# A change to a kernel

A Trainium2 kernel in Tile. Each change is traced through the code before it is run; then its result is given, and at the end why.

## The inputs

From the reference program:

~~~python
kernel_name = 'mk_gnn_ffn_d1_gnn_r16_0cce89'
~~~

The reference program's inputs, by name, type and shape:

~~~text
x: float32 [3125, 256]
src: int32 [103125]
dst: int32 [103125]
edge_weight1: float32 [103125, 1]
L0_gnn_mW1: float32 [513, 256]
L0_gnn_mb1: float32 [256]
L0_gnn_ln_g: float32 [256]
L0_gnn_ln_b: float32 [256]
L0_gnn_mW2: float32 [256, 256]
L0_gnn_mb2: float32 [256]
L0_gnn_uW1: float32 [512, 256]
L0_gnn_ub1: float32 [256]
L0_gnn_uW2: float32 [256, 256]
L0_gnn_ub2: float32 [256]
L0_ffn_attention_mask: float32 [8, 1, 1, 256]
L0_ffn_wr: float32 [256, 1]
L0_ffn_br: float32 [1]
L0_ffn_w1: float32 [256, 1024]
L0_ffn_b1: float32 [1024]
L0_ffn_w2: float32 [1024, 256]
L0_ffn_b2: float32 [256]
~~~

## The kernel

This version passes the check below.

~~~python
from contextlib import ExitStack
import concourse.bass as bass
import concourse.tile as tile
from concourse import mybir
from concourse._compat import with_exitstack
F32 = mybir.dt.float32
F16 = mybir.dt.float16
I16 = mybir.dt.int16
I32 = mybir.dt.int32
AF = mybir.ActivationFunctionType
ALU = mybir.AluOpType
PSUM = bass.MemoryType.PSUM
DRAM = bass.MemoryType.DRAM
N, D, E = 3125, 256, 103125
EPS = 1e-5
KK = 1561
NBN, NB = 62, 51
CAP = 17
BT = [CAP] * 50 + [8]
TILES = [(k, t) for k in range(NB) for t in range(BT[k])]
NT = len(TILES)
LN, EC = 125, 825
SC, NS = 30, 28
ROUNDS = [(0, 14), (14, 28)]
RUN, JR = 4, 1024
CAPR = CAP * 128 // RUN
MAINR = NT * 128 // RUN
SPILLR = NS * JR
DUMP = MAINR + SPILLR
NROWS = DUMP + NS * JR
MAGIC = 12582912.0
DOFF = 1562
class Kit:
    pass
def rsqrt_steps(nc, v, u, r):
    V = nc.vector
    c = 1 - 2.2e-4
    return [
        lambda: V.tensor_scalar(u.bitcast(I32), v.bitcast(I32), 0.5, float(0x1FBB4F2E - 2 * (1 << 23)),
                                op0=ALU.mult, op1=ALU.add),
        lambda: V.reciprocal(r, u),
        lambda: V.scalar_tensor_tensor(r, v, c / 16, r, op0=ALU.mult, op1=ALU.mult),
        lambda: V.scalar_tensor_tensor(u, u, c, r, op0=ALU.mult, op1=ALU.add),
        lambda: V.reciprocal(r, u),
        lambda: V.scalar_tensor_tensor(r, v, 4.0 / 16, r, op0=ALU.mult, op1=ALU.mult),
        lambda: V.tensor_add(u, u, r),
        lambda: V.reciprocal(r, u),
    ]
def rsqrt(nc, pool, v, P, n, nm):
    u = pool.tile([P, n], F32, name=nm + "u")
    r = pool.tile([P, n], F32, name=nm + "r")
    for f in rsqrt_steps(nc, v, u, r):
        f()
    return r
def iota(nc, t, pattern, base, cm):
    nc.gpsimd.iota(t, pattern=pattern, base=base, channel_multiplier=cm, allow_small_or_imprecise_dtypes=True)
def constants(tc, g, cp):
    nc = tc.nc
    V = nc.vector
    ia = cp.tile([128, 128], I32, name="ia")
    nc.gpsimd.iota(ia, pattern=[[1, 128]], base=0, channel_multiplier=-1)
    g.ia = ia
    g.idf = cp.tile([128, 128], F32, name="idf")
    V.tensor_scalar(g.idf, ia, 0.0, None, op0=ALU.is_equal)
    g.idh = cp.tile([128, 128], F16, name="idh")
    V.tensor_copy(g.idh, g.idf)
    g.iota1 = cp.tile([128, 64], F16, name="iota1")
    iota(nc, g.iota1, [[1, 64]], 1, 0)
    V.memset(g.iota1[:, NBN:], -1.0)
    pr = cp.tile([128, 2], F32, name="pr")
    iota(nc, pr[:, 0:1], [[0, 1]], 1, 1)
    g.pid = cp.tile([128, 1], F32, name="pid")
    V.tensor_scalar(pr[:, 1:2], pr[:, 0:1], 64.5, -64.0, op0=ALU.is_gt, op1=ALU.mult)
    V.tensor_add(pr[:, 0:1], pr[:, 0:1], pr[:, 1:2])
    V.tensor_scalar(pr[:, 1:2], pr[:, 0:1], NBN + 0.5, -100.0, op0=ALU.is_gt, op1=ALU.mult)
    V.tensor_add(g.pid, pr[:, 0:1], pr[:, 1:2])
def w2_prep(tc, g, cp, mW2, mb2, ln_g, ln_b):
    nc = tc.nc
    V = nc.vector
    with tc.tile_pool(name="w2p", bufs=1) as p, tc.tile_pool(name="w2ps", bufs=1, space=PSUM) as ps:
        w = p.tile([128, 2, 256], F32, name="w2w")
        nc.sync.dma_start(w, mW2.rearrange("(c p) n -> p c n", p=128))
        gb = p.tile([128, 2, 2], F32, name="w2g")
        nc.scalar.dma_start(gb[:, :, 0], ln_g.rearrange("(c p) -> p c", p=128))
        nc.scalar.dma_start(gb[:, :, 1], ln_b.rearrange("(c p) -> p c", p=128))
        b2 = p.tile([1, 256], F32, name="w2b")
        nc.scalar.dma_start(b2, mb2[None, :])
        d = p.tile([128, 2, 1], F32, name="w2l")
        V.tensor_sub(d, gb[:, :, 1:2], gb[:, :, 0:1])
        lb = p.tile([128, 2, 128], F32, name="w2lb")
        V.tensor_copy(lb, d.to_broadcast([128, 2, 128]))
        on = p.tile([1, 128], F32, name="w2on")
        V.memset(on, 1.0)
        u = ps.tile([128, 256], F32, name="w2u")
        for c in range(2):
            nc.tensor.matmul(u, lb[:, c, :], w[:, c, :], start=(c == 0), stop=False)
        nc.tensor.matmul(u, on, b2, start=False, stop=True)
        us = p.tile([128, 256], F32, name="w2us")
        V.tensor_scalar(us, u, 1.0 / 256, None, op0=ALU.mult)
        ws = p.tile([128, 2, 256], F32, name="w2s")
        for c in range(2):
            V.scalar_tensor_tensor(ws[:, c, :], w[:, c, :], gb[:, c, 0:1], us, op0=ALU.mult, op1=ALU.add)
        g.W2h = cp.tile([128, 2, 256], F16, name="W2h")
        g.W2l = cp.tile([128, 2, 256], F16, name="W2l")
        V.tensor_copy(g.W2h, ws)
        V.tensor_sub(g.W2l, ws, g.W2h)
def node_prologue(tc, g, cp, ex, x, mW1, mb1, ub2, Bd, xhd):
    nc = tc.nc
    V = nc.vector
    P = lambda n, b, **kw: ex.enter_context(tc.tile_pool(name=n, bufs=b, **kw))
    c1 = P("npc", 1)
    p = P("np", 2)
    ps = P("nps", 1, space=PSUM)
    W = c1.tile([128, 4, 256], F32, name="W1")
    nc.sync.dma_start(W, mW1[0:512].rearrange("(c p) n -> p c n", p=128))
    r2 = c1.tile([2, 256], F32, name="r2")
    nc.scalar.dma_start(r2[0:1], mb1[None, :])
    nc.scalar.dma_start(r2[1:2], mW1[512:513])
    ub = c1.tile([125, 256], F32, name="ub2")
    nc.scalar.dma_start(ub, bass.AP(tensor=ub2.tensor, offset=ub2.offset, ap=[[0, 125], [1, 256]]))
    ii = c1.tile([2, 64], I32, name="l2i")
    nc.gpsimd.iota(ii, pattern=[[1, 64]], base=0, channel_multiplier=-NBN)
    l2 = c1.tile([2, 64], F32, name="l2")
    la = c1.tile([2, 64], F32, name="l2a")
    V.tensor_scalar(l2, ii, 0.0, None, op0=ALU.is_ge)
    V.tensor_scalar(la, ii, float(NBN), None, op0=ALU.is_lt)
    V.tensor_mul(l2, l2, la)
    nid = c1.tile([128, 64], F16, name="nid")
    V.tensor_scalar(nid[64:128], g.ia[64:128, 64:128], 0.0, -1.0, op0=ALU.is_equal, op1=ALU.mult)
    def bin_rows(k):
        n = min(NBN, N - k * NBN)
        ap = ps.tile([128, 256], F32, name="apt")
        for o in (0, 64):
            nc.tensor.matmul(ap[o:o + 64], l2, r2, start=True, stop=True)
        for c in range(2):
            for o in (0, 64):
                nc.tensor.matmul(ap[o:o + n], g.hT[:, c, k * NBN:k * NBN + n], W[:, c, :], start=False, stop=True,
                                 skip_group_check=True)
        nc.scalar.copy(g.T[:, k, :], ap)
        nc.tensor.matmul(ap[64:128], nid[64:128], g.T[64:128, k, :], start=False, stop=True, skip_group_check=True)
        nc.scalar.copy(g.T[64:128, k, :], ap[64:128])
    k = 0
    for t in range(25):
        j = t % 3
        if j == 0:
            n = min(3, 25 - t)
            xa = p.tile([125, 3, 256], F32, name="xa", bufs=1)
            nc.sync.dma_start(xa[:, :n], x.rearrange("(t p) d -> p t d", p=125)[:, t:t + n])
            st = p.tile([125, 3, 2], F32, name="nst")
            v = p.tile([125, 3], F32, name="nv")
            nb = p.tile([125, 3], F32, name="nnb")
            for i in range(n):
                s6 = p.tile([125, 6], F32, name="s6")
                V.bn_stats(s6, xa[:, i])
                V.bn_aggr(st[:, i], s6)
            V.tensor_scalar(v[:, :n], st[:, :n, 1], EPS, None, op0=ALU.add)
            r = rsqrt(nc, p, v[:, :n], 125, n, "nr")
            V.scalar_tensor_tensor(nb[:, :n], st[:, :n, 0], -1.0, r, op0=ALU.mult, op1=ALU.mult)
        h = p.tile([125, 256], F32, name="h")
        nc.scalar.activation(h, xa[:, j], AF.Identity, bias=nb[:, j:j + 1], scale=r[:, j:j + 1])
        xh = p.tile([125, 256], F32, name="xh", bufs=1)
        nc.gpsimd.tensor_add(xh, h, xa[:, j])
        nc.gpsimd.tensor_add(xh, xh, ub)
        nc.sync.dma_start(xhd[t * 125:(t + 1) * 125], xh)
        tp = ps.tile([128, 2, 125], F32, name="tp")
        for c in range(2):
            nc.tensor.transpose(tp[:, c, :], h[:, c * 128:(c + 1) * 128], g.idf[:125, :125])
        nc.scalar.copy(g.hT[:, :, t * 125:(t + 1) * 125], tp)
        bp = ps.tile([125, 256], F32, name="bp")
        for c in range(2):
            nc.tensor.matmul(bp, g.hT[:, c, t * 125:(t + 1) * 125], W[:, 2 + c, :], start=(c == 0), stop=(c == 1))
        bs = p.tile([125, 256], F32, name="bs", bufs=1)
        nc.scalar.copy(bs, bp)
        nc.sync.dma_start(Bd[t * 125:(t + 1) * 125], bs)
        while k < NB and min((k + 1) * NBN, N) <= (t + 1) * 125:
            bin_rows(k)
            k += 1
class Sort:
    def __init__(self, tc, g, ex, src, dst, d2, table):
        self.tc, self.g, self.table = tc, g, table
        self.src = src.rearrange("(p c) -> p c", p=LN)
        self.dst = dst.rearrange("(p c) -> p c", p=LN)
        self.d2 = d2.rearrange("(p c) o -> p (c o)", p=LN)
        nc = tc.nc
        V = nc.vector
        P = lambda n, b, **kw: ex.enter_context(tc.tile_pool(name=n, bufs=b, **kw))
        self.c1 = c1 = P("so_c", 1)
        self.w = P("so_w", 1)
        self.oh = P("so_oh", 2)
        self.rc = P("so_rc", 2)
        self.pa = P("so_pa", 2, space=PSUM)
        self.pm = P("so_pm", 1, space=PSUM)
        zr = c1.tile([128, 384], I32, name="zr")
        nc.gpsimd.memset(zr, 0)
        tv = table[:DUMP].rearrange("r w -> (r w)")
        o, tot = 0, DUMP * 12 // 128
        while o < tot:
            m = 384 if tot - o >= 384 else tot - o
            n = min(4, (tot - o) // m)
            nc.sync.dma_start(tv[o * 128:(o + n * m) * 128].rearrange("(p n f) -> p n f", p=128, n=n),
                              zr[:, None, :m].to_broadcast([128, n, m]))
            o += n * m
        NB1 = NB + 1
        self.SL = c1.tile([128, 128], F16, name="SL")
        V.tensor_scalar(self.SL, g.ia, 0.0, None, op0=ALU.is_gt)
        self.U = c1.tile([128, 128], F32, name="U")
        V.tensor_copy(self.U, self.SL)
        self.nsh = c1.tile([128, 128], F32, name="nsh")
        V.tensor_scalar(self.nsh, g.ia, 1.0, -1.0, op0=ALU.is_equal, op1=ALU.mult)
        self.on = c1.tile([NB1, NB1], F32, name="on")
        V.memset(self.on, 1.0)
        self.ek = c1.tile([128, 2 * NB1], F16, name="ek")
        V.memset(self.ek, 0.0)
        V.memset(self.ek[:, NB1:NB1 + 1], 1.0)
        pi = c1.tile([128, NB], I32, name="pi")
        nc.gpsimd.iota(pi, pattern=[[-1, NB]], base=0, channel_multiplier=1)
        self.pat = c1.tile([128, NB], F16, name="pat")
        pt2 = c1.tile([128, NB], F16, name="pt2")
        V.tensor_scalar(self.pat, pi, 0.0, 64.0, op0=ALU.is_equal, op1=ALU.mult)
        V.tensor_scalar(pt2, pi, 64.0, None, op0=ALU.is_equal)
        V.tensor_add(self.pat, self.pat, pt2)
        self.iL = c1.tile([128, 128, SC], F16, name="iL")
        iota(nc, self.iL, [[1, 128], [0, SC]], 0, 0)
        self.iJ = c1.tile([116, JR], F16, name="iJ")
        iota(nc, self.iJ, [[1, JR]], 0, 0)
        self.jj = c1.tile([128, 8], F32, name="jj")
        iota(nc, self.jj, [[128, 8]], 0, 1)
        self.kb = c1.tile([NB1, NS], F32, name="kb")
        self.cap = c1.tile([NB1, NS], F32, name="cap")
        kd = c1.tile([NB1, NS], F32, name="kd")
        kp = c1.tile([NB1, NS], F32, name="kp")
        iota(nc, self.kb, [[0, NS]], 0, CAPR)
        iota(nc, kd, [[JR, NS]], DUMP, 0)
        iota(nc, kp, [[0, NS]], 0, 1)
        V.tensor_scalar(self.cap, kp, float(NB), None, op0=ALU.is_equal)
        V.tensor_sub(kd, kd, self.kb)
        V.tensor_mul(kd, kd, self.cap)
        V.tensor_add(self.kb, self.kb, kd)
        V.tensor_scalar(self.cap, kp, float(NB - 1), float((BT[NB - 1] - CAP) * 128 // RUN), op0=ALU.is_equal,
                        op1=ALU.mult)
        V.tensor_scalar(self.cap, self.cap, float(CAPR), None, op0=ALU.add)
        self.car = c1.tile([NB1, 2], F32, name="car")
        V.memset(self.car, 0.0)
    def prefix(self, x, n, nm):
        V = self.tc.nc.vector
        t = [self.w.tile([NB + 1, n], F32, name=nm + "%d" % i) for i in range(2)]
        d, i = 1, 0
        while d < n:
            y = t[i]
            V.tensor_copy(y[:, :d], x[:, :d])
            V.tensor_add(y[:, d:], x[:, d:], x[:, :n - d])
            x, d, i = y, 2 * d, 1 - i
        return x
    def round(self, s0, s1):
        tc, g, nc = self.tc, self.g, self.tc.nc
        V, w, pm = nc.vector, self.w, self.pm
        NB1 = NB + 1
        ns = s1 - s0
        C = ns * SC
        ec = min(EC, s1 * SC) - s0 * SC
        H = C // 2
        cs = slice(s0 * SC, s0 * SC + ec)
        srci = w.tile([LN, C], I32, name="srci")
        dsti = w.tile([LN, C], I32, name="dsti")
        d2f = w.tile([LN, C], F32, name="d2f")
        nc.sync.dma_start(srci[:, :ec], self.src[:, cs])
        nc.scalar.dma_start(dsti[:, :ec], self.dst[:, cs])
        nc.scalar.dma_start(d2f[:, :ec], self.d2[:, cs])
        bn = w.tile([LN, C], F16, name="bn")
        F = [w.tile([LN, C], F16, name="fld%d" % i) for i in range(4)]
        if ec < C:
            V.memset(bn[:, ec:], -1.0)
            for f in F:
                V.memset(f[:, ec:], 0.0)
        s1_ = w.tile([LN, C], F32, name="s1")
        t = w.tile([LN, C], F32, name="t")
        V.tensor_scalar(s1_[:, :ec], srci[:, :ec], 1.0, None, op0=ALU.add)
        V.tensor_scalar(t[:, :ec], s1_[:, :ec], 1.0 / NBN, (0.5 - 1.0) / NBN - 0.5, op0=ALU.mult, op1=ALU.add)
        V.tensor_scalar(t[:, :ec], t[:, :ec], MAGIC, MAGIC, op0=ALU.add, op1=ALU.subtract)
        V.tensor_copy(bn[:, :ec], t[:, :ec])
        V.scalar_tensor_tensor(F[2][:, :ec], t[:, :ec], -float(NBN), s1_[:, :ec], op0=ALU.mult, op1=ALU.add)
        V.tensor_scalar(F[3][:, :ec], dsti[:, :ec], -float(DOFF), None, op0=ALU.add)
        MK = w.tile([LN, NB, C], F16, name="MK")
        cnt = w.tile([NB1, ns, SC], F32, name="cnt")
        ct = self.pa.tile([NB1, 2, 512], F32, name="pa")
        for k in range(NB):
            V.tensor_scalar(MK[:, k], bn, float(k), None, op0=ALU.is_equal)
            for h in range(2):
                nc.tensor.matmul(ct[:, h, :H], self.ek[:LN, NB1 - k:2 * NB1 - k], MK[:, k, h * H:(h + 1) * H],
                                 start=(k == 0), stop=(k == NB - 1))
        V.tensor_copy(cnt.rearrange("k s c -> k (s c)").rearrange("k (h c) -> k h c", h=2), ct[:, :, :H])
        ab = [w.tile([NB1, ns, SC], F32, name="pf%d" % i) for i in range(2)]
        x, d, i = cnt, 1, 0
        while d < SC:
            y = ab[i]
            V.tensor_copy(y[:, :, :d], x[:, :, :d])
            V.tensor_add(y[:, :, d:], x[:, :, d:], x[:, :, :SC - d])
            x, d, i = y, 2 * d, 1 - i
        inc, exc = x, ab[i]
        S = lambda nm: w.tile([NB1, ns], F32, name=nm)
        r = S("r")
        V.tensor_scalar(r, inc[:, :, SC - 1], 1.0 / RUN, (RUN - 1.0) / RUN - 0.375, op0=ALU.mult, op1=ALU.add)
        V.tensor_scalar(r, r, MAGIC, MAGIC, op0=ALU.add, op1=ALU.subtract)
        V.tensor_sub(exc, inc, cnt)
        sp = pm.tile([NB1, 4, ns], F32, name="sp")
        nc.tensor.matmul(sp[:, 0], self.U[:NB1, :NB1], r, start=True, stop=True)
        ro = S("ro")
        V.tensor_copy(ro, sp[:, 0])
        V.scalar_tensor_tensor(exc, ro[:, :, None].to_broadcast([NB1, ns, SC]), float(RUN), exc, op0=ALU.mult,
                               op1=ALU.add)
        ST = w.tile([128, C], F16, name="ST")
        V.memset(ST, 0.0)
        exf = exc.rearrange("k s c -> k (s c)")
        q = inc.rearrange("k s c -> k (s c)")
        V.tensor_scalar(q, exf, 1.0 / 64, 0.5 / 64 - 0.5, op0=ALU.mult, op1=ALU.add)
        V.tensor_scalar(q, q, MAGIC, MAGIC, op0=ALU.add, op1=ALU.subtract)
        V.tensor_copy(ST[:NB], q[:NB])
        V.scalar_tensor_tensor(ST[64:64 + NB], q[:NB], -64.0, exf[:NB], op0=ALU.mult, op1=ALU.add)
        m = s1_
        V.memset(m, float(RUN * JR))
        for k in range(NB):
            R = self.pa.tile([LN, 2, 512], F32, name="pa")
            for h in range(2):
                nc.tensor.matmul(R[:, h, :H], self.SL[:LN, :LN], MK[:, k, h * H:(h + 1) * H], start=True, stop=False)
                nc.tensor.matmul(R[:, h, :H], self.pat[:115, k:k + 1].to_broadcast([115, LN]),
                                 ST[:115, h * H:(h + 1) * H], start=False, stop=True)
            V.copy_predicated(m.rearrange("p (h c) -> p h c", h=2),
                              MK[:, k].rearrange("p (h c) -> p h c", h=2).bitcast(I16), R[:, :, :H])
        pre = S("pre")
        inr = self.prefix(r, ns, "pr")
        V.tensor_sub(pre, inr, r)
        V.tensor_scalar(pre, pre, self.car[:, 0:1], None, op0=ALU.add)
        V.tensor_add(self.car[:, 0:1], self.car[:, 0:1], inr[:, ns - 1:ns])
        room = S("room")
        V.tensor_sub(room, self.cap[:, s0:s1], pre)
        V.tensor_scalar(room, room, 0.0, None, op0=ALU.max)
        V.tensor_tensor(room, room, r, op=ALU.min)
        sr = S("sr")
        V.tensor_sub(sr, r, room)
        ins = self.prefix(sr, ns, "sq")
        nc.tensor.matmul(sp[:, 1, 0:1], self.U[:NB1, :NB1], ins[:, ns - 1:ns], start=True, stop=True)
        nc.tensor.matmul(sp[:, 2, 0:1], self.on, ins[:, ns - 1:ns], start=True, stop=True)
        l1, l2 = S("l1"), S("l2_")
        brk = w.tile([116, ns], F32, name="brk")
        V.memset(brk, 1.0e6)
        V.tensor_copy(brk[:NB1], ro)
        V.tensor_add(l1, self.kb[:, s0:s1], pre)
        V.tensor_sub(l1, l1, ro)
        V.tensor_add(room, ro, room)
        V.tensor_copy(brk[64:64 + NB], room[:NB])
        V.tensor_sub(l2, ins, sr)
        V.tensor_scalar(l2, l2, sp[:, 1, 0:1], float(MAINR), op0=ALU.add, op1=ALU.add)
        V.tensor_scalar(l2, l2, self.car[:, 1:2], None, op0=ALU.add)
        V.tensor_sub(l2, l2, room)
        V.tensor_add(self.car[:, 1:2], self.car[:, 1:2], sp[:, 2, 0:1])
        nc.tensor.matmul(sp[:, 3], g.idf[:NB1, :NB1], l1, start=True, stop=False)
        nc.tensor.matmul(sp[:, 3], self.nsh[:NB1, :NB1], l2, start=False, stop=True)
        dd = w.tile([116, ns], F32, name="dd")
        V.memset(dd, 0.0)
        V.tensor_copy(dd[:NB1], sp[:, 3])
        V.tensor_sub(dd[64:64 + NB], l2[:NB], l1[:NB])
        DD = w.tile([116, ns, 3], F16, name="DD")
        dh = w.tile([116, ns], F32, name="dh")
        V.tensor_scalar(dh, dd, 1.0 / 128, MAGIC, op0=ALU.mult, op1=ALU.add)
        V.tensor_scalar(dh, dh, MAGIC, None, op0=ALU.subtract)
        V.tensor_copy(DD[:, :, 0], dh)
        V.scalar_tensor_tensor(DD[:, :, 1], dh, -128.0, dd, op0=ALU.mult, op1=ALU.add)
        V.memset(DD[:, :, 2], 0.0)
        V.memset(DD[:NB1, :, 2], 1.0)
        nc.scalar.copy(F[0][:, :ec], d2f[:, :ec])
        V.tensor_sub(F[1][:, :ec], d2f[:, :ec], F[0][:, :ec])
        mi, ti = srci, dsti
        lo = w.tile([LN, C], F16, name="lo")
        co = w.tile([LN, C], F16, name="co")
        V.tensor_copy(mi, m)
        V.tensor_scalar(ti, mi, 2, 127, op0=ALU.logical_shift_right, op1=ALU.bitwise_and)
        V.tensor_copy(lo, ti)
        V.tensor_scalar(ti, mi, 9, 2, op0=ALU.logical_shift_right, op1=ALU.logical_shift_left)
        V.tensor_scalar(mi, mi, 3, None, op0=ALU.bitwise_and)
        V.tensor_add(co, ti, mi)
        for s in range(ns):
            sl = slice(s * SC, (s + 1) * SC)
            LO = self.oh.tile([LN, 128, SC], F16, name="LO")
            CO = self.oh.tile([LN, 32, SC], F16, name="CO")
            VV = self.oh.tile([LN, 4, 32, SC], F16, name="VV")
            V.tensor_tensor(LO, self.iL[:LN], lo[:, None, sl].to_broadcast([LN, 128, SC]), op=ALU.is_equal)
            V.tensor_tensor(CO, self.iL[:LN, :32], co[:, None, sl].to_broadcast([LN, 32, SC]), op=ALU.is_equal)
            for i in range(4):
                V.tensor_tensor(VV[:, i], CO, F[i][:, None, sl].to_broadcast([LN, 32, SC]), op=ALU.mult)
            cm = self.rc.tile([116, JR], F16, name="cm")
            V.tensor_scalar(cm, self.iJ, brk[:, s:s + 1], None, op0=ALU.is_ge)
            pp = self.pa.tile([128, 2, 512], F32, name="pa")
            ps = pp[:, 0, :128].rearrange("p (f c) -> p f c", f=4)
            for c in range(SC):
                nc.tensor.matmul(ps, LO[:, :, c], VV[:, :, :, c], start=(c == 0), stop=(c == SC - 1))
            pd = pp[:, 1, :24].rearrange("p (h w) -> p h w", h=8)
            for h in range(8):
                nc.tensor.matmul(pd[:, h], cm[:, h * 128:(h + 1) * 128], DD[:, s, :], start=True, stop=True)
            rec = self.rc.tile([128, 32, 3], I32, name="rec")
            rh = rec.bitcast(F16)
            V.tensor_scalar(rec[:, :, 0], ps[:, 3], float(DOFF), None, op0=ALU.add)
            nc.scalar.copy(rh[:, :, 2:5], ps[:, 0:3].rearrange("p f c -> p c f"))
            nc.scalar.activation(rh.rearrange("p (h i) w -> p h i w", i=RUN)[:, :, :, 5],
                                 pd[:, :, 2:3].to_broadcast([128, 8, RUN]), AF.Copy, bias=-1.0)
            dx = self.rc.tile([128, 8], F32, name="dx")
            di = self.rc.tile([128, 8], I32, name="di")
            V.scalar_tensor_tensor(dx, pd[:, :, 0], 128.0, self.jj, op0=ALU.mult, op1=ALU.add)
            V.tensor_add(di, dx, pd[:, :, 1])
            for h in range(8):
                i = nc.gpsimd.indirect_dma_start(
                    out=self.table, out_offset=bass.IndirectOffsetOnAxis(ap=di[:, h:h + 1], axis=0),
                    in_=rec[:, RUN * h:RUN * h + RUN].rearrange("p i w -> p (i w)"), in_offset=None)
                if s0 + s or h:
                    tc.declare_no_dep(i.ins, group="scatter", reason="distinct rows")
                tc.add_to_no_dep_group("scatter", i.ins)
class Pipe:
    L0, L1, LO = 13, 10, 20
    def __init__(self, tc, g, ex, table, Bd, aT, planes):
        self.tc, self.nc, self.g, self.Bd, self.aT = tc, tc.nc, g, Bd, aT
        self.NP = (NT + 1) // 2
        self.NG = (self.NP + 3) // 4
        P = lambda n, b, **kw: ex.enter_context(tc.tile_pool(name=n, bufs=b, **kw))
        self.po = P("ml_o", 3)
        self.ps = P("ml_s", 5)
        self.p = P("ml_p", 3)
        self.pst = P("ml_st", 3)
        self.pp = P("ps_pre", 1, space=PSUM)
        self.pz = P("ps_zt", 2, space=PSUM)
        self.py = P("ps_y", 2, space=PSUM)
        self.pa = P("ps_a", 2, space=PSUM)
        self.pt = P("ps_t", 1, space=PSUM)
        self.R = P("ml_r", 1).tile([128, NT, 3], I32, name="Rall")
        self.RH = self.R.bitcast(F16)
        self.rec = table[:MAINR].rearrange("r (i w) -> (r i) w", w=3)
        self.planes = planes
        self.G, self.Q, self.rsq, self.AG = {}, {}, [], {}
    def load(self):
        nc = self.nc
        for k in range(NB):
            t0, n = k * CAP, BT[k]
            e = (nc.sync, nc.scalar)[k % 2]
            e.dma_start(self.R[:, t0:t0 + n], self.rec[t0 * 128:(t0 + n) * 128].rearrange("(p t) w -> p t w", p=128))
        for t0 in range(0, NT, 128):
            n = min(128, NT - t0)
            tp = self.pt.tile([128, 3, 128], F16, name="tp")
            for i, f in enumerate((4, 2, 3)):
                nc.tensor.transpose(tp[:n, i], self.RH[:, t0:t0 + n, f], self.g.idh)
            pl = self.po.tile([128, 3, 128], F16, name="pl")
            nc.scalar.copy(pl[:n], tp[:n])
            nc.sync.dma_start(self.planes[:, t0 * 128:(t0 + n) * 128].rearrange("f (t p) -> t f p", p=128), pl[:n])
    def tiles(self, q):
        return list(range(2 * q, min(2 * q + 2, NT)))
    def gt(self, y):
        return list(range(8 * y, min(8 * y + 8, NT)))
    def X(self, y):
        nc = self.nc
        n, a = len(self.gt(y)), 8 * y
        d = self.G[y] = {}
        x = d["x"] = self.po.tile([128, 1024], F16, name="x")
        pl = self.planes[0:1, a * 128:(a + n) * 128]
        nc.sync.dma_start(x[:, :n * 128], bass.AP(tensor=pl.tensor, offset=pl.offset, ap=[[0, 128], [1, n * 128]]))
    def oh_ops(self, y):
        nc, g = self.nc, self.g
        n, a = len(self.gt(y)), 8 * y
        d = self.G[y]
        ot = d["ot"] = self.po.tile([128, 1024], F16, name="ot")
        of = d["of"] = self.po.tile([128, 8, 64], F32, name="of", bufs=7)
        d["s"] = self.ps.tile([128, 8, 256], F32, name="s")
        d["st"] = self.pst.tile([128, 4, 2, 3], F32, name="st")
        pl = self.planes[1:3, a * 128:(a + n) * 128]
        def onehot_t():
            nc.vector.tensor_scalar(ot[:, :n * 128], d["x"][:, :n * 128], g.pid, None, op0=ALU.is_equal)
            nc.sync.dma_start(ot[62:64, :n * 128], pl)
            nc.sync.dma_start(ot[126:128, :n * 128], pl)
        def onehot(h):
            m = slice(h * (n // 2), n if h else n // 2)
            k = m.stop - m.start
            if k:
                nc.vector.tensor_tensor(of[:, m], g.iota1[:, None, :].to_broadcast([128, k, 64]),
                                        self.RH[:, a + m.start:a + m.stop, 4:5].to_broadcast([128, k, 64]),
                                        op=ALU.is_equal)
        return [onehot_t, lambda: onehot(0), lambda: onehot(1)]
    def pre(self, q):
        nc, d, ts = self.nc, self.G[q // 4], self.tiles(q)
        j0 = 2 * (q % 4)
        pre = self.pp.tile([128, 2, 256], F32, name="pre")
        for j, t in enumerate(ts):
            nc.tensor.matmul(pre[:, j], d["ot"][:, (j0 + j) * 128:(j0 + j + 1) * 128], self.g.T[:, TILES[t][0], :],
                             start=True, stop=True)
        self.Q[q] = dict(pre=pre)
    def gather(self, q):
        nc, d, ts = self.nc, self.G[q // 4], self.tiles(q)
        J, j0, s = len(ts), 2 * (q % 4), d["s"]
        nc.scalar.copy(s[:, j0:j0 + J], self.Q[q]["pre"][:, :J])
        for j, t in enumerate(ts):
            nc.gpsimd.indirect_dma_start(out=s[:, j0 + j], out_offset=None, in_=self.Bd,
                                         in_offset=bass.IndirectOffsetOnAxis(ap=self.R[:, t, 0:1], axis=0),
                                         compute_op=ALU.add)
    def silu1(self, q):
        j0 = 2 * (q % 4)
        sj = self.G[q // 4]["s"][:, j0:j0 + len(self.tiles(q))]
        self.nc.scalar.activation(sj, sj, AF.Silu)
    def stats(self, q):
        V, d, J, j0 = self.nc.vector, self.G[q // 4], len(self.tiles(q)), 2 * (q % 4)
        st = d["st"]
        assert J == 2
        V.bn_stats(st[:, j0 // 2].rearrange("p a b -> p (a b)"), d["s"][:, j0:j0 + 2].rearrange("p t f -> p f t"))
    def rs_ops(self, y):
        V, d, n = self.nc.vector, self.G[y], len(self.gt(y))
        stf = d["st"].rearrange("p a b c -> p (a b) c")
        mean, m2 = stf[:, :n, 1], stf[:, :n, 2]
        v, u, r, nb = (self.pst.tile([128, 8], F32, name=c)[:, :n] for c in ("v", "u", "r", "nb"))
        d["r"], d["nb"] = r, nb
        return [lambda: V.tensor_scalar(v, m2, 1.0 / 256, EPS, op0=ALU.mult, op1=ALU.add)] + \
            rsqrt_steps(self.nc, v, u, r) + \
            [lambda: V.scalar_tensor_tensor(nb, mean, -1.0, r, op0=ALU.mult, op1=ALU.mult),
             lambda: V.tensor_scalar(nb, nb, 1.0, None, op0=ALU.add)]
    def pop(self, n):
        for _ in range(min(n, len(self.rsq))):
            self.rsq.pop(0)()
    def norm(self, q):
        V, d, j0 = self.nc.vector, self.G[q // 4], 2 * (q % 4)
        z = self.Q[q]["z"] = self.p.tile([128, 2, 256], F32, name="z")
        for j in range(len(self.tiles(q))):
            i = j0 + j
            V.tensor_scalar(z[:, j], d["s"][:, i], d["r"][:, i:i + 1], d["nb"][:, i:i + 1], op0=ALU.mult, op1=ALU.add)
    def trans(self, q):
        e = self.Q[q]
        zt = e["zt"] = self.pz.tile([128, 2, 2, 128], F32, name="zt")
        for j in range(len(self.tiles(q))):
            for c in range(2):
                self.nc.tensor.transpose(zt[:, j, c], e["z"][:, j, c * 128:(c + 1) * 128], self.g.idf)
    def high(self, q):
        e, J = self.Q[q], len(self.tiles(q))
        e["zh"] = self.p.tile([128, 2, 2, 128], F16, name="zh")
        self.nc.scalar.copy(e["zh"][:, :J], e["zt"][:, :J])
    def low(self, q):
        e, J = self.Q[q], len(self.tiles(q))
        e["zl"] = self.p.tile([128, 2, 2, 128], F16, name="zl")
        self.nc.vector.tensor_sub(e["zl"][:, :J], e["zt"][:, :J], e["zh"][:, :J])
    def mm2(self, q):
        nc, e, g = self.nc, self.Q[q], self.g
        y = e["y"] = self.py.tile([128, 2, 256], F32, name="y")
        for j in range(len(self.tiles(q))):
            for c in range(2):
                nc.tensor.matmul(y[:, j], e["zh"][:, j, c], g.W2h[:, c], start=(c == 0), stop=False)
                nc.tensor.matmul(y[:, j], e["zh"][:, j, c], g.W2l[:, c], start=False, stop=False)
            for c in range(2):
                nc.tensor.matmul(y[:, j], e["zl"][:, j, c], g.W2h[:, c], start=False, stop=(c == 1))
    def silu2(self, q):
        e, J = self.Q[q], len(self.tiles(q))
        e["m"] = self.p.tile([128, 2, 256], F32, name="m")
        self.nc.scalar.activation(e["m"][:, :J], e["y"][:, :J], AF.Silu)
    def aggr(self, q):
        nc, e, d, j0 = self.nc, self.Q.pop(q), self.G[q // 4], 2 * (q % 4)
        done = []
        for j, t in enumerate(self.tiles(q)):
            k, tt = TILES[t]
            if tt == 0:
                self.AG[k] = self.pa.tile([128, 256], F32, name="ag")
            o = (tt % 2) * 64
            nc.tensor.matmul(self.AG[k][o:o + 64], d["of"][:, j0 + j, :], e["m"][:, j], start=(tt < 2),
                             stop=(tt >= BT[k] - 2))
            if tt == BT[k] - 1:
                done.append(k)
        return done
    def out1(self, k):
        self.ags = self.p.tile([128, 256], F32, name="ags", bufs=2)
        self.nc.scalar.copy(self.ags, self.AG.pop(k))
    def out2(self, k):
        self.tp = self.pt.tile([128, 2, 128], F32, name="tp")
        for c in range(2):
            self.nc.tensor.transpose(self.tp[:, c], self.ags[:, c * 128:(c + 1) * 128], self.g.idf)
    def out3(self, k):
        n = min(NBN, N - k * NBN)
        o = self.aT[:, :, k * NBN:k * NBN + n]
        self.nc.vector.tensor_copy(o, self.tp[:, :, 0:n])
        self.nc.vector.tensor_add(o, o, self.tp[:, :, 64:64 + n])
    def run(self):
        ok = lambda q: 0 <= q < self.NP
        ohq, outq = [], []
        def do(f, q):
            if ok(q):
                return f(q)
        L0, L1 = self.L0, self.L1
        for q in range(-self.LO, self.NP + 6):
            y, ph = divmod(q + self.LO, 4)
            if ph == 0 and y < self.NG:
                self.X(y)
            do(self.trans, q + 2)
            done = do(self.aggr, q - 2) or []
            do(self.mm2, q)
            do(self.pre, q + L0)
            nxt = []
            for st, k in outq:
                if st == 1:
                    self.out2(k)
                    nxt.append((2, k))
            do(self.gather, q + L0 - 1)
            do(self.silu2, q - 1)
            do(self.high, q + 2)
            do(self.silu1, q + L1)
            for st, k in outq:
                if st == 0:
                    self.out1(k)
                    nxt.append((1, k))
            self.pop(1)
            do(self.low, q + 1)
            self.pop(2)
            for st, k in outq:
                if st == 2:
                    self.out3(k)
            outq = nxt + [(0, k) for k in done]
            if ph == 1 and 0 <= y - 1 < self.NG:
                ohq = self.oh_ops(y - 1)
            if ohq:
                ohq.pop(0)()
            do(self.norm, q + 3)
            self.pop(1)
            p = q + L1 - 1
            if ok(p):
                self.stats(p)
                if p % 4 == 3 or p == self.NP - 1:
                    self.rsq += self.rs_ops(p // 4)
        assert not outq and not self.rsq and not ohq
def spill(tc, g, nrows, table, Td, Bd, aT, mW1):
    nc = tc.nc
    V = nc.vector
    with tc.tile_pool(name="sp0", bufs=1) as p0:
        nf = p0.tile([1, 1], F32, name="nf")
        ni = p0.tile([1, 1], I32, name="ni")
        V.tensor_scalar(nf, nrows, RUN / 128.0, 0.5 - RUN / 256.0, op0=ALU.mult, op1=ALU.add)
        V.tensor_scalar(nf, nf, MAGIC, MAGIC, op0=ALU.add, op1=ALU.subtract)
        V.tensor_copy(ni, nf)
        n = nc.values_load(ni, min_val=0, max_val=SPILLR * RUN // 128)
        with tc.If(n > 0), ExitStack() as ex:
            P = lambda nm, b, **kw: ex.enter_context(tc.tile_pool(name=nm, bufs=b, **kw))
            c1, p, ps = P("sp_c", 1), P("sp_p", 1), P("sp_ps", 1, space=PSUM)
            nc.sync.dma_start(Td.rearrange("p k d -> p (k d)"), g.T.rearrange("p k d -> p (k d)"))
            wd = c1.tile([128, 256], F32, name="wd")
            wr = mW1[512:513]
            nc.sync.dma_start(wd, bass.AP(tensor=wr.tensor, offset=wr.offset, ap=[[0, 128], [1, 256]]))
            io = c1.tile([128, N], F32, name="io")
            iota(nc, io, [[1, N]], 0, 0)
            Tr = Td.rearrange("p k d -> (p k) d")
            rec = table[MAINR:DUMP].rearrange("r (i w) -> (r i) w", w=3)
            with tc.For_i(0, n, 1) as i:
                R = p.tile([128, 3], I32, name="R")
                nc.sync.dma_start(R, rec[bass.ds(i * 128, 128)])
                RH = R.bitcast(F16)
                f = p.tile([128, 8], F32, name="f")
                V.tensor_copy(f[:, 0:4], RH[:, 2:6])
                V.tensor_scalar(f[:, 4:5], f[:, 2:3], 0.5, None, op0=ALU.is_gt)
                V.scalar_tensor_tensor(f[:, 5:6], f[:, 3:4], float(NBN), f[:, 2:3], op0=ALU.mult, op1=ALU.add)
                V.tensor_mul(f[:, 5:6], f[:, 5:6], f[:, 4:5])
                V.tensor_scalar(f[:, 5:6], f[:, 5:6], -1.0, None, op0=ALU.add)
                V.tensor_scalar(f[:, 6:7], f[:, 2:3], 1.0, -1.0, op0=ALU.max, op1=ALU.add)
                V.scalar_tensor_tensor(f[:, 6:7], f[:, 6:7], float(NB), f[:, 3:4], op0=ALU.mult, op1=ALU.add)
                V.tensor_scalar(f[:, 7:8], f[:, 6:7], 64.0 * NB, None, op0=ALU.add)
                ri = p.tile([128, 2], I32, name="ri")
                V.tensor_copy(ri, f[:, 6:8])
                V.tensor_add(f[:, 0:1], f[:, 0:1], f[:, 1:2])
                gh = p.tile([128, 2, 256], F16, name="gh")
                gb = p.tile([128, 256], F32, name="gb")
                off = bass.IndirectOffsetOnAxis
                for h in range(2):
                    nc.gpsimd.indirect_dma_start(out=gh[:, h], out_offset=None, in_=Tr, in_offset=off(ap=ri[:, h:h + 1], axis=0))
                nc.gpsimd.indirect_dma_start(out=gb, out_offset=None, in_=Bd, in_offset=off(ap=R[:, 0:1], axis=0))
                s = p.tile([128, 256], F32, name="s")
                V.tensor_add(s, gb, gh[:, 0])
                V.tensor_add(s, s, gh[:, 1])
                V.scalar_tensor_tensor(s, wd, f[:, 0:1], s, op0=ALU.mult, op1=ALU.add)
                nc.scalar.activation(s, s, AF.Silu)
                st = p.tile([128, 6], F32, name="st")
                mv = p.tile([128, 2], F32, name="mv")
                v = p.tile([128, 1], F32, name="v")
                V.bn_stats(st, s)
                V.bn_aggr(mv, st)
                V.tensor_scalar(v, mv[:, 1:2], EPS, None, op0=ALU.add)
                r = rsqrt(nc, p, v, 128, 1, "sr")
                z = p.tile([128, 256], F32, name="z")
                V.tensor_scalar(z, s, mv[:, 0:1], r, op0=ALU.subtract, op1=ALU.mult)
                V.tensor_scalar(z, z, 1.0, None, op0=ALU.add)
                zt = ps.tile([128, 2, 128], F32, name="zt")
                for c in range(2):
                    nc.tensor.transpose(zt[:, c], z[:, c * 128:(c + 1) * 128], g.idf)
                zh = p.tile([128, 2, 128], F16, name="zh")
                zl = p.tile([128, 2, 128], F16, name="zl")
                V.tensor_copy(zh, zt)
                V.tensor_sub(zl, zt, zh)
                y = ps.tile([128, 256], F32, name="y")
                for j, (a, b) in enumerate(((zh, g.W2h), (zh, g.W2l), (zl, g.W2h))):
                    for c in range(2):
                        nc.tensor.matmul(y, a[:, c], b[:, c], start=(j + c == 0), stop=(j + c == 3))
                m = p.tile([128, 256], F32, name="m")
                nc.scalar.activation(m, y, AF.Silu)
                oh = p.tile([128, N], F32, name="oh")
                V.tensor_scalar(oh, io, f[:, 5:6], None, op0=ALU.is_equal)
                for c in range(2):
                    for o in range(0, N, 500):
                        k = min(500, N - o)
                        pa = ps.tile([128, 500], F32, name="pa", bufs=2)
                        nc.tensor.matmul(pa[:, :k], m[:, c * 128:(c + 1) * 128], oh[:, o:o + k], start=True, stop=True)
                        V.tensor_add(aT[:, c, o:o + k], aT[:, c, o:o + k], pa[:, :k])
def split16(nc, pool, src, shape, nm):
    hi = pool.tile(shape, F16, name=nm + "h")
    lo = pool.tile(shape, F16, name=nm + "l")
    nc.vector.tensor_copy(hi, src)
    nc.vector.tensor_sub(lo, src, hi)
    return hi, lo
def node_epilogue(tc, g, aT, exh, xhd, out, uW1, ub1, uW2, wr, br, w1, b1, w2, b2):
    nc = tc.nc
    V = nc.vector
    blocks = [(b * 4, 4) for b in range(6)] + [(24, 1)]
    with ExitStack() as ex:
        P = lambda n, b, **kw: ex.enter_context(tc.tile_pool(name=n, bufs=b, **kw))
        c1 = P("ep_c", 1)
        xn16 = [c1.tile([128, 2, N], F16, name="xnT%d" % i) for i in range(2)]
        base = c1.tile([125, 25, 256], F32, name="base")
        wt = c1.tile([125, 25], F32, name="wt")
        W1 = c1.tile([128, 4, 256], F32, name="uW1")
        nc.sync.dma_start(W1, uW1.rearrange("(c p) n -> p c n", p=128))
        W2 = c1.tile([128, 2, 256], F32, name="uW2")
        nc.sync.dma_start(W2, uW2.rearrange("(c p) n -> p c n", p=128))
        ub = c1.tile([128, 2], F32, name="ub")
        nc.sync.dma_start(ub, ub1.rearrange("(c p) -> p c", p=128))
        wrb = c1.tile([125, 256], F32, name="wrb")
        nc.sync.dma_start(wrb, bass.AP(tensor=wr.tensor, offset=wr.offset, ap=[[0, 125], [1, 256]]))
        brb = c1.tile([125, 1], F32, name="brb")
        nc.sync.dma_start(brb, bass.AP(tensor=br.tensor, offset=br.offset, ap=[[0, 125], [1, 1]]))
        fb1 = c1.tile([128, 8], F32, name="fb1")
        nc.sync.dma_start(fb1, b1.rearrange("(c p) -> p c", p=128))
        with tc.tile_pool(name="ep_w", bufs=1) as pw:
            t = pw.tile([128, 2, 1024], F32, name="fw1")
            nc.sync.dma_start(t, w1.rearrange("(c p) n -> p c n", p=128))
            F1h, F1l = split16(nc, c1, t, [128, 2, 1024], "F1")
            t = pw.tile([128, 8, 256], F32, name="fw2")
            nc.sync.dma_start(t, w2.rearrange("(c p) n -> p c n", p=128))
            F2h, F2l = split16(nc, c1, t, [128, 8, 256], "F2")
            t = pw.tile([1, 256], F32, name="fb2")
            nc.sync.dma_start(t, b2[None, :])
            B2h, B2l = split16(nc, c1, t, [1, 256], "B2")
        one = c1.tile([1, 128], F16, name="one")
        V.memset(one, 1.0)
        before = c1.tile([125, 125], F32, name="before")
        V.tensor_scalar(before, g.ia[:125, :125], 0.0, None, op0=ALU.is_lt)
        pst, pp = P("ep_st", 2), P("ep_ps", 1, space=PSUM)
        p = exh.enter_context(tc.tile_pool(name="ep_p", bufs=2, side="right"))
        for bt, nt in blocks:
            n0, n = bt * 125, nt * 125
            y1 = p.tile([128, 2, 500], F32, name="y1")
            for oc in range(2):
                u = pp.tile([128, 500], F32, name="u", bufs=2)
                for kc in range(4):
                    rhs = (g.hT if kc < 2 else aT)[:, kc % 2, n0:n0 + n]
                    nc.tensor.matmul(u[:, :n], W1[:, kc, oc * 128:(oc + 1) * 128], rhs, start=(kc == 0), stop=(kc == 3))
                nc.scalar.activation(y1[:, oc, :n], u[:, :n], AF.Silu, bias=ub[:, oc:oc + 1])
            xh = p.tile([125, 4, 256], F32, name="xh")
            nc.sync.dma_start(xh[:, :nt], xhd[n0:n0 + n].rearrange("(t p) d -> p t d", p=125))
            st = pst.tile([125, 4, 2], F32, name="st")
            for j in range(nt):
                ps = pp.tile([125, 256], F32, name="o2", bufs=2)
                for c in range(2):
                    nc.tensor.matmul(ps, y1[:, c, j * 125:(j + 1) * 125], W2[:, c], start=(c == 0), stop=(c == 1))
                V.tensor_add(xh[:, j], ps, xh[:, j])
                s6 = pst.tile([125, 6], F32, name="s6")
                V.bn_stats(s6, xh[:, j])
                V.bn_aggr(st[:, j], s6)
            v = pst.tile([125, 4], F32, name="v")
            V.tensor_scalar(v[:, :nt], st[:, :nt, 1], EPS, None, op0=ALU.add)
            r = rsqrt(nc, pst, v[:, :nt], 125, nt, "er")
            for j in range(nt):
                t = bt + j
                xn = p.tile([125, 256], F32, name="xn")
                V.tensor_scalar(xn, xh[:, j], st[:, j, 0:1], r[:, j:j + 1], op0=ALU.subtract, op1=ALU.mult)
                nc.gpsimd.tensor_add(base[:, t], xh[:, j], xn)
                sc = p.tile([125, 256], F32, name="sc")
                V.scalar_tensor_tensor(sc, xn, 1.0, wrb, op0=ALU.mult, op1=ALU.mult, accum_out=wt[:, t:t + 1])
                tp = pp.tile([128, 2, 125], F32, name="tp", bufs=2)
                for c in range(2):
                    nc.tensor.transpose(tp[:, c], xn[:, c * 128:(c + 1) * 128], g.idf[:125, :125])
                sl = slice(t * 125, (t + 1) * 125)
                nc.scalar.copy(xn16[0][:, :, sl], tp)
                V.tensor_sub(xn16[1][:, :, sl], tp, xn16[0][:, :, sl])
        V.tensor_scalar(wt, wt, brb, None, op0=ALU.add)
        wrow = c1.tile([125, 25, 125], F32, name="wrow")
        for t0 in range(0, 25, 4):
            n = min(4, 25 - t0)
            tp = pp.tile([125, 4, 125], F32, name="tp", bufs=2)
            for j in range(n):
                nc.tensor.transpose(tp[:, j], wt[:, t0 + j:t0 + j + 1].to_broadcast([125, 125]), g.idf[:125, :125])
            nc.scalar.copy(wrow[:, t0:t0 + n], tp[:, :n])
        rk = c1.tile([125, 3, 25], F32, name="rk")
        V.memset(rk, 0.0)
        scr = c1.tile([125, 25, 125], F16, name="scr")
        cw = c1.tile([125, 25], F32, name="cw")
        def rank(t):
            s = wt[:, t:t + 1]
            if t:
                V.tensor_scalar(scr[:, :t], wrow[:, :t], s, None, op0=ALU.is_ge, op1=ALU.add, accum_out=rk[:, 0, t:t + 1])
            V.tensor_scalar(scr[:, t:], wrow[:, t:], s, None, op0=ALU.is_gt, op1=ALU.add, accum_out=rk[:, 1, t:t + 1])
            V.scalar_tensor_tensor(scr[:, t], wrow[:, t], s, before, op0=ALU.is_equal, op1=ALU.mult,
                                   accum_out=rk[:, 2, t:t + 1])
            c = cw[:, t:t + 1]
            V.tensor_add(c, rk[:, 0, t:t + 1], rk[:, 1, t:t + 1])
            V.tensor_add(c, c, rk[:, 2, t:t + 1])
            V.scalar_tensor_tensor(c, c, float(KK), s, op0=ALU.is_lt, op1=ALU.mult)
        exh.close()
        p = P("ep_q", 2)
        for bt, nt in blocks:
            n0, n = bt * 125, nt * 125
            hh = p.tile([128, 8, 500], F16, name="hh")
            hl = p.tile([128, 8, 500], F16, name="hl")
            for oc in range(8):
                u = pp.tile([128, 500], F32, name="u", bufs=2)
                i = 0
                for c in range(2):
                    for a, b in ((F1h, 0), (F1h, 1), (F1l, 0)):
                        nc.tensor.matmul(u[:, :n], a[:, c, oc * 128:(oc + 1) * 128], xn16[b][:, c, n0:n0 + n],
                                         start=(i == 0), stop=(i == 5))
                        i += 1
                hf = p.tile([128, 500], F32, name="hf")
                nc.scalar.activation(hf[:, :n], u[:, :n], AF.Gelu_apprx_tanh, bias=fb1[:, oc:oc + 1])
                V.tensor_copy(hh[:, oc, :n], hf[:, :n])
                V.tensor_sub(hl[:, oc, :n], hf[:, :n], hh[:, oc, :n])
            for j in range(nt):
                rank(bt + j)
            for j in range(nt):
                t = bt + j
                sl = slice(j * 125, (j + 1) * 125)
                ps = pp.tile([125, 256], F32, name="o2", bufs=2)
                nc.tensor.matmul(ps, one[:, :125], B2h, start=True, stop=False)
                nc.tensor.matmul(ps, one[:, :125], B2l, start=False, stop=False)
                for oc in range(8):
                    nc.tensor.matmul(ps, hh[:, oc, sl], F2h[:, oc], start=False, stop=False)
                    nc.tensor.matmul(ps, hh[:, oc, sl], F2l[:, oc], start=False, stop=False)
                    nc.tensor.matmul(ps, hl[:, oc, sl], F2h[:, oc], start=False, stop=(oc == 7))
                ot = p.tile([125, 256], F32, name="ot", bufs=3)
                V.scalar_tensor_tensor(ot, ps, cw[:, t:t + 1], base[:, t], op0=ALU.mult, op1=ALU.add)
                nc.sync.dma_start(out[t * 125:(t + 1) * 125], ot)
@with_exitstack
def gnn_ffn_kernel(ctx, tc, x, src, dst, edge_weight1, mW1, mb1, ln_g, ln_b, mW2, mb2, uW1, ub1, uW2, ub2,
                   wr, br, w1, b1, w2, b2, out):
    nc = tc.nc
    g = Kit()
    cp = ctx.enter_context(tc.tile_pool(name="cp", bufs=1))
    dr = ctx.enter_context(tc.tile_pool(name="dr", bufs=1, space=DRAM))
    table = dr.tile([NROWS, 12], I32, name="table")
    Bd = dr.tile([N, 256], F32, name="Bd")
    xhd = dr.tile([N, 256], F32, name="xhd")
    Td = dr.tile([128, NB, 256], F16, name="Td")
    planes = dr.tile([3, NT * 128], F16, name="planes")
    exh, ext = ExitStack(), ExitStack()
    g.hT = exh.enter_context(tc.tile_pool(name="pht", bufs=1, side="right")).tile([128, 2, N], F32, name="hT")
    g.T = ext.enter_context(tc.tile_pool(name="ptt", bufs=1, side="right")).tile([128, NB, 256], F16, name="T")
    constants(tc, g, cp)
    w2_prep(tc, g, cp, mW2, mb2, ln_g, ln_b)
    nsp = cp.tile([1, 1], F32, name="nsp")
    with ExitStack() as ex:
        so = Sort(tc, g, ex, src, dst, edge_weight1, table)
        with tc.high_priority():
            for s0, s1 in ROUNDS:
                so.round(s0, s1)
        node_prologue(tc, g, cp, ex, x, mW1, mb1, ub2, Bd, xhd)
        nc.vector.tensor_copy(nsp, so.car[0:1, 1:2])
    aT = cp.tile([128, 2, N], F32, name="aT")
    with ExitStack() as ex:
        pipe = Pipe(tc, g, ex, table, Bd, aT, planes)
        pipe.load()
        with tc.manual_schedule():
            pipe.run()
    spill(tc, g, nsp, table, Td, Bd, aT, mW1)
    ext.close()
    node_epilogue(tc, g, aT, exh, xhd, out, uW1, ub1, uW2, wr, br, w1, b1, w2, b2)
_INS = ["x", "src", "dst", "edge_weight1", "L0_gnn_mW1", "L0_gnn_mb1", "L0_gnn_ln_g", "L0_gnn_ln_b", "L0_gnn_mW2",
        "L0_gnn_mb2", "L0_gnn_uW1", "L0_gnn_ub1", "L0_gnn_uW2", "L0_gnn_ub2", "L0_ffn_wr", "L0_ffn_br", "L0_ffn_w1",
        "L0_ffn_b1", "L0_ffn_w2", "L0_ffn_b2"]
_OUTS = [((N, D), "float32")]
def kernel(**inputs):
    import numpy as _np
    import concourse.bacc as _bacc
    import concourse.tile as _tile
    from concourse import mybir as _mybir
    from concourse.bass_utils import run_bass_kernel_spmd as _run
    nc = _bacc.Bacc("TRN2", target_bir_lowering=False, num_devices=1)
    arrays, args = {}, []
    for name in _INS:
        a = _np.ascontiguousarray(inputs[name])
        arrays[f"in_{name}_dram"] = a
        args.append(nc.dram_tensor(f"in_{name}_dram", a.shape, _mybir.dt.from_np(a.dtype), kind="ExternalInput").ap())
    for i, (shape, dtype) in enumerate(_OUTS):
        dt = _mybir.dt.from_np(_np.dtype(dtype))
        args.append(nc.dram_tensor(f"out_{i}_dram", shape, dt, kind="ExternalOutput").ap())
    with _tile.TileContext(nc) as tc:
        gnn_ffn_kernel(tc, *args)
    r = _run(nc, [arrays], core_ids=[0])
    return r.results[0]["out_0_dram"]
~~~

## The check

Each version is built for the chip and then run in the instruction-level simulator with its race detector on. The run must end, and the outputs must be finite and agree with the reference within bounds. A version can fail by a data race, a semaphore race, a deadlock, NaN or inf, wrong values, a read of memory that it has not written, or a refusal by the build. The simulator fills memory that was never written with NaN and refuses most reads of bytes that still belong to an earlier tile. Tile gives a tile its slot at its first write; tiles of one tag take their slots in the order in which the code first writes them, while other ready work may be reordered; a deadlock over slots is found when the kernel is built.

## Change 1, to the kernel above

~~~diff
--- before.py
+++ after.py
@@ -414,18 +414,17 @@
                     tc.declare_no_dep(i.ins, group="scatter", reason="distinct rows")
                 tc.add_to_no_dep_group("scatter", i.ins)
 class Pipe:
-    L0, L1, LO = 13, 10, 20
+    L0, L1, LO = 18, 14, 26
     def __init__(self, tc, g, ex, table, Bd, aT, planes):
         self.tc, self.nc, self.g, self.Bd, self.aT = tc, tc.nc, g, Bd, aT
         self.NP = (NT + 1) // 2
         self.NG = (self.NP + 3) // 4
         P = lambda n, b, **kw: ex.enter_context(tc.tile_pool(name=n, bufs=b, **kw))
         self.po = P("ml_o", 3)
-        self.ps = P("ml_s", 5)
+        self.ps = P("ml_s", 6)
         self.p = P("ml_p", 3)
         self.pst = P("ml_st", 3)
-        self.pp = P("ps_pre", 1, space=PSUM)
-        self.pz = P("ps_zt", 2, space=PSUM)
+        self.pp = P("ps_pre", 2, space=PSUM)
         self.py = P("ps_y", 2, space=PSUM)
         self.pa = P("ps_a", 2, space=PSUM)
         self.pt = P("ps_t", 1, space=PSUM)
@@ -524,29 +523,35 @@
         for j in range(len(self.tiles(q))):
             i = j0 + j
             V.tensor_scalar(z[:, j], d["s"][:, i], d["r"][:, i:i + 1], d["nb"][:, i:i + 1], op0=ALU.mult, op1=ALU.add)
+    def high(self, q):
+        e = self.Q[q]
+        if q % 2 == 0:
+            self.hl = self.p.tile([128, 4, 2, 256], F16, name="hl")
+        e["hlt"] = self.hl
+        e["hl"] = self.hl[:, 2 * (q % 2):2 * (q % 2) + 2]
+        self.nc.scalar.copy(e["hl"][:, :, 0], e["z"])
+    def low(self, q):
+        e = self.Q[q]
+        self.nc.vector.tensor_sub(e["hl"][:, :, 1], e["z"], e["hl"][:, :, 0])
     def trans(self, q):
-        e = self.Q[q]
-        zt = e["zt"] = self.pz.tile([128, 2, 2, 128], F32, name="zt")
-        for j in range(len(self.tiles(q))):
-            for c in range(2):
-                self.nc.tensor.transpose(zt[:, j, c], e["z"][:, j, c * 128:(c + 1) * 128], self.g.idf)
-    def high(self, q):
-        e, J = self.Q[q], len(self.tiles(q))
-        e["zh"] = self.p.tile([128, 2, 2, 128], F16, name="zh")
-        self.nc.scalar.copy(e["zh"][:, :J], e["zt"][:, :J])
-    def low(self, q):
-        e, J = self.Q[q], len(self.tiles(q))
-        e["zl"] = self.p.tile([128, 2, 2, 128], F16, name="zl")
-        self.nc.vector.tensor_sub(e["zl"][:, :J], e["zt"][:, :J], e["zh"][:, :J])
+        if q % 2 == 0 and q < self.NP - 1:
+            return
+        n = 2 * (q % 2) + 2
+        zt = self.p.tile([128, 4, 2, 2, 128], F16, name="zt")
+        self.nc.sync.dma_start_transpose(zt[:, :n].rearrange("p t h c e -> p (t h c) e"),
+                                         self.Q[q]["hlt"][:, :n].rearrange("p t h f -> p (t h f)"))
+        for i in range(n // 2):
+            self.Q[q - (n // 2 - 1) + i]["zt"] = zt[:, 2 * i:2 * i + 2]
     def mm2(self, q):
         nc, e, g = self.nc, self.Q[q], self.g
         y = e["y"] = self.py.tile([128, 2, 256], F32, name="y")
         for j in range(len(self.tiles(q))):
+            zt = e["zt"][:, j]
             for c in range(2):
-                nc.tensor.matmul(y[:, j], e["zh"][:, j, c], g.W2h[:, c], start=(c == 0), stop=False)
-                nc.tensor.matmul(y[:, j], e["zh"][:, j, c], g.W2l[:, c], start=False, stop=False)
+                nc.tensor.matmul(y[:, j], zt[:, 0, c], g.W2h[:, c], start=(c == 0), stop=False)
+                nc.tensor.matmul(y[:, j], zt[:, 0, c], g.W2l[:, c], start=False, stop=False)
             for c in range(2):
-                nc.tensor.matmul(y[:, j], e["zl"][:, j, c], g.W2h[:, c], start=False, stop=(c == 1))
+                nc.tensor.matmul(y[:, j], zt[:, 1, c], g.W2h[:, c], start=False, stop=(c == 1))
     def silu2(self, q):
         e, J = self.Q[q], len(self.tiles(q))
         e["m"] = self.p.tile([128, 2, 256], F32, name="m")
@@ -587,7 +592,6 @@
             y, ph = divmod(q + self.LO, 4)
             if ph == 0 and y < self.NG:
                 self.X(y)
-            do(self.trans, q + 2)
             done = do(self.aggr, q - 2) or []
             do(self.mm2, q)
             do(self.pre, q + L0)
@@ -598,14 +602,15 @@
                     nxt.append((2, k))
             do(self.gather, q + L0 - 1)
             do(self.silu2, q - 1)
-            do(self.high, q + 2)
+            do(self.high, q + 6)
             do(self.silu1, q + L1)
             for st, k in outq:
                 if st == 0:
                     self.out1(k)
                     nxt.append((1, k))
             self.pop(1)
-            do(self.low, q + 1)
+            do(self.low, q + 5)
+            do(self.trans, q + 5)
             self.pop(2)
             for st, k in outq:
                 if st == 2:
@@ -615,7 +620,7 @@
                 ohq = self.oh_ops(y - 1)
             if ohq:
                 ohq.pop(0)()
-            do(self.norm, q + 3)
+            do(self.norm, q + 7)
             self.pop(1)
             p = q + L1 - 1
             if ok(p):
~~~

### Trace

1. Hunks in order.
 - `L0, L1, LO = 18, 14, 26` (were 13, 10, 20): offsets of pre/gather, silu1/stats and X.
 - `ml_s` goes from 5 to 6 slots. `ps_pre` goes from 1 to 2 banks. Pool `ps_zt` (2 banks) is removed.
 - `high`/`low` now split `z` (SBUF) into one f16 tile `hl` [128,4,2,256] per pair of q.
 - `trans` becomes a DMA transpose from `hl` into `zt` [128,4,2,2,128] f16, once per pair, on the sync queue.
 - `mm2` reads `zt[:, j]` with h=0 as high and h=1 as low.
 - `run`: trans moves after low at q+5, high to q+6, low to q+5, norm to q+7.

2. Constants: NT = 50·17+8 = 858, NP = 429, NG = 108. Every q has two tiles, since NT is even. The last q is 428, which is even, and its group 107 has n = 2.

3. Space. PSUM: pre 2, y 2, ag 2, tp 1 make 7 banks of 8.
 SBUF bytes per partition, with small tiles rounded up to 32:
 - `ml_o`: 3·(2048+2048+768) + 7·2048 = 28928.
 - `ml_s`: 6·8192 = 49152.
 - `ml_p`: 3·(z 2048 + hl 4096 + zt 4096 + m 2048) + 2·1024 = 38912.
 - `ml_st`: 672. `ml_r`: 10304.
 - `cp`, with aT: 512+512+256+128+32+32+1024+1024+32+25024 = 28576.
 - hT 25024, T 26112.
 The sum is 207680. The Trainium skill's SBUF page leaves about 208 KiB = 212992 usable after the descriptor scratch. That is about 5,200 bytes to spare, so it fits.

4. Does every producer precede its consumer? Iteration numbers for pair member q:
 - pre q-18, gather q-17, silu1 q-14, stats q-13, norm q-7, high q-6, low q-5, trans q-5 (odd q), mm2 q, silu2 q+1, aggr q+2.
 - q=0: norm in -7, high in -6, low in -5; `trans(0)` returns. q=1: high in -5, low in -4, and trans in -4 stands after low in the code. mm2(0) runs in 0 and finds `zt`.
 - Middle, q=200/201: low(201) and trans(201) in 196, mm2 in 200 and 201.
 - Last, q=428: low in 423. `q % 2 == 0 and q < self.NP - 1` is false, so trans runs with n = 2 and reads only `hlt[:, :2]`, exactly what high and low of 428 wrote. The loop sets `Q[428]["zt"] = zt[:, 0:2]`.
 For odd q, n = 4 and the loop sets `Q[q-1]` and `Q[q]`; both still exist, as `Q.pop` comes only in iteration q+2.

5. Is the statistic ready before norm? Group y's `rs_ops` (1+8+2 = 11 closures) are queued at the end of iteration 4y+3-13 = 4y-10. Iterations 4y-9 and 4y-8 pop four each, and 4y-7 pops 1+2 before `do(self.norm, q + 7)`. That is 11, so exactly enough.
 Tail: group 106 is queued in 414 and group 107 in 415. Group 106 ends in 417 before norm(424) of that iteration. Group 107 needs 11 more: 1 in 417, four each in 418 and 419, two in 420. norm(428) is in 421. The final asserts on `rsq`, `ohq` and `outq` hold, as the loop runs to 434 and out3 of the last bin is in 433.

6. Slots: can a first write wait on a reader that stands behind it?
 - `s`: first write 4y-17, last read norm(4y+3) in 4y-4; reuse by y+6 in 4y+7.
 - `of`, 7 slots: write 4y-20 (`ohq` starts in 4y-21 with `ot`), last read aggr in 4y+5; reuse in 4y+8.
 - `ot`: 4y-21 to 4y-15, reuse 4y-9. `x`: 4y-26 to 4y-21, reuse 4y-14.
 - `st`: 4y-13 to 4y-7, reuse 4y-1. `r`, `nb`: last read 4y-4, reuse from 4y+3 on.
 - `z`: read by low in q-5; z(q+3) is written in q-4.
 - `hl` (even q): written q-6, read by trans in q-4; reuse in q.
 - `zt`: written q-4, last read mm2(q+1) in q+1; reuse in q+2.
 - `pre`: pre(i+18) needs pre(i+16), copied in iteration i-1.
 All reuses come after the last reader in code order, so no cycle forms.

7. Do the removed waits matter? The old trans/high/low chain waited PE to ACT to DVE through PSUM. Now the chain is DVE norm, ACT high, DVE low, DMA, PE. `hl` is written by ACT (`[:, :, 0]`) and DVE (`[:, :, 1]`), and the DMA reads both halves; `zt` is a tile that the DMA writes and the matmuls read. All accesses go through pool tiles, so Tile orders them by semaphore. No undeclared access was added; the only `declare_no_dep` is in Sort.

8. Is the transpose legal? It is issued from sync, so HWDGE. Its type is f16, two bytes; 128 partitions; destination in SBUF; offsets are whole tile starts. The Trainium skill's DMA page demands those and warns that two transposing streams corrupt each other. Here all transposes are on `nc.sync`; the gathers on GpSimd are without transpose. One stream only, so that warning does not apply.
 Sync-queue neighbours are x loads and the `ot` rows; they wait on DVE work that stands earlier in the code.

9. Layout. Input `p (t h f)` has rows = edges and 512·n columns. Output [128, 4n, 128] has block (t h c), and f = c·128+p, so `zt[p,t,h,c,e] = hl[e,t,h,c*128+p]`. That is the stationary shape [feature, edge], and `W2h[:, c]` holds feature c·128+p. The product matches the old `zh`/`zl`, provided that the call splits the columns into blocks of 128 in order. The printed lines do not show the builder's handling of the three-dimensional output; the shapes count the same, 4n·128 columns.

10. Values: `high` rounds z to f16 and `low` takes the rounded remainder, as before. Transposing first or rounding first gives the same numbers. `low` has f32 and f16 SBUF inputs at partition 0, both legal for VectorE; ScalarE `high` has shapes [128,2,256] on both sides. `mm2` keeps start on the first c and stop on the last.

11. Weighing: offsets, slots, space and tail all close. The riskiest new access is the DMA transpose of `hl` into `zt`; its order is closed by `do(self.trans, q + 5)` after `do(self.low, q + 5)`, and its legality by f16, sync and SBUF destination. What remains is the block order of the call, with wrong values or a build refusal if it differs. The forecast is a pass.

Verdict before the run: it passes the check (chance of passing: 77 in 100).

### Result

The version passed the check.

## Why change 1 passed

A near version read memory that it had not written, or went out of bounds:

~~~text
RuntimeError: Attempt to read data for sbuf tensor hl_5206 (id: 510) accessed memory that's potentially conflicting with
  - CO_3486 (line 384, id: 289)
  - LO_3567 (line 383, id: 295)
  - CO_3568 (line 384, id: 296)
~~~

From that version to this one:

~~~diff
--- before.py
+++ after.py
@@ -528,4 +528,5 @@
         if q % 2 == 0:
             self.hl = self.p.tile([128, 4, 2, 256], F16, name="hl")
+        e["hlt"] = self.hl
         e["hl"] = self.hl[:, 2 * (q % 2):2 * (q % 2) + 2]
         self.nc.scalar.copy(e["hl"][:, :, 0], e["z"])
@@ -539,5 +540,5 @@
         zt = self.p.tile([128, 4, 2, 2, 128], F16, name="zt")
         self.nc.sync.dma_start_transpose(zt[:, :n].rearrange("p t h c e -> p (t h c) e"),
-                                         self.hl[:, :n].rearrange("p t h f -> p (t h f)"))
+                                         self.Q[q]["hlt"][:, :n].rearrange("p t h f -> p (t h f)"))
         for i in range(n // 2):
             self.Q[q - (n // 2 - 1) + i]["zt"] = zt[:, 2 * i:2 * i + 2]
~~~

The place that could most easily have broken is the name `self.hl`. Within one iteration the code runs `do(self.high, q + 6)` before `do(self.trans, q + 5)`. For an odd `q + 5` that transposes, `q + 6` is even, so `high` has already run `self.hl = self.p.tile(...)`. By then the attribute names the next pair's tile.

The near version read `self.hl[:, :n]` in `trans`. In iteration -4, `high(2)` makes the second tile and fills only positions 0 and 1 of the first free axis, and of those only the `[:, :, 0]` half. `low(2)` comes in iteration -3, and `high(3)` and `low(3)` come in -3 and -2. `trans(1)`, with n = 4, would then read all four positions, three quarters of their elements unwritten. The message fits: a read of `hl_5206` meets bytes that still belong to `CO` and `LO` tiles of Sort. That this is the first such trip is likely, as the message names no trip.

`e["hlt"] = self.hl`, set in `high(q)`, ties each q to its own tile, and `self.Q[q]["hlt"]` reads it back. For q = 1 that tile has been filled by `high` and `low` of 0 and 1, the last of them in iteration -4 ahead of `trans(1)`. The deciding rule, a name rebound before a later reader, comes from the code.

The trace in hindsight. The forecast was right. Step 4 decided most of it: it ordered `high`, `low` and `trans` and named `hlt` in the last trip. The trace did not ask which tile `self.hl` names when `trans` runs, although step 6's times show the next `hl` first written in iteration q-4, the same one as the transpose; its closing line, `trans` after `low`, holds in the near version too. Recounted and confirmed: 207680 bytes with about 5,200 to spare, 7 PSUM banks, 11 `rs_ops` closures done before norm, and `out3` of the last bin in 433. Step 9 rested on a guess about the builder's block order for the three-dimensional output; the pass settles that in the simulator, with the chip not run.

To carry over. When a software pipeline keeps a tile in an object attribute shared by stages, check whether a stage called earlier in the same trip rebinds it for the next item before a later stage reads it for the old one.
